# A change to a kernel

A Trainium2 kernel in raw Bass. Each change is traced through the code before it is run; then its result is given, and at the end why.

## The inputs

From the reference program:

~~~python
kernel_name = 'mk_adj_ffn_d1_adj_r2_23b90b'
~~~

The reference program's inputs, by name, type and shape:

~~~text
x: float32 [3327, 128]
adj: float32 [3327, 3327]
L0_gnn_gat_W: float32 [3, 128, 128]
L0_gnn_gat_a: float32 [3, 256, 1]
L0_gnn_edge_Wih: float32 [384, 128]
L0_gnn_edge_Whh: float32 [384, 128]
L0_gnn_edge_bih: float32 [384]
L0_gnn_edge_bhh: float32 [384]
L0_gnn_node_Wih: float32 [384, 128]
L0_gnn_node_Whh: float32 [384, 128]
L0_gnn_node_bih: float32 [384]
L0_gnn_node_bhh: float32 [384]
L0_ffn_Wr: float32 [128, 8]
L0_ffn_br: float32 [8]
L0_ffn_ln_g: float32 [8, 128]
L0_ffn_ln_b: float32 [8, 128]
L0_ffn_W1: float32 [8, 128, 512]
L0_ffn_b1: float32 [8, 512]
L0_ffn_W2: float32 [8, 512, 128]
L0_ffn_b2: float32 [8, 128]
~~~

## The kernel

This version passes the check below. Parts that the changes do not touch are left out, as marked.

~~~python
from contextlib import ExitStack
import concourse.bass as bass
import numpy as np
from concourse import mybir
F32 = mybir.dt.float32
BF16 = mybir.dt.bfloat16
U32 = mybir.dt.uint32
I32 = mybir.dt.int32
ALU = mybir.AluOpType
ACT = mybir.ActivationFunctionType
AX = mybir.AxisListType
P = 128
NODES = 3327
TILES = (NODES + P - 1) // P
ROWS = TILES * P
PAD = ROWS - 1
D = 128
HEADS = 3
ALPHA = 0.2
NEG_INF = -9000000000000000.0
EPS = 1e-05
U = 2 * HEADS
PARTS = 3
TW = D + 2 * HEADS + 2
SEG = 4
QUAD = 32
SEG_FIRST = [0, 7, 14, 20, 26]
SEG_COLS = 7 * P
SEG_CAP = P + QUAD
CHUNKS = SEG_CAP * SEG // P
SLOTS = CHUNKS * P
ROUNDS = SEG_CAP // 8
UCOLS = PARTS * U + 1
BUFS = 4
DEPTH = 6
ZBUFS = 3
LOOPED = TILES // BUFS * BUFS
ZC = HEADS * SLOTS
HR = HEADS * P
GB = 416
GBLOCKS = ROWS // GB
EXPERTS = 8
HID = 512
HC = HID // P
TOP = 2
BLOCKS_E = TILES + 1
SPARE = EXPERTS
STEPS = -(-(TOP * TILES + EXPERTS - 1) // 6) * 6
XW = D + 2
XBUFS = 6
WBUFS = 3
SCAN = 16
class Chain:
    def __init__(self, eng, sem):
        self.eng, self.sem, self.base, self.n, self.turn, self.per = eng, sem, 0, 0, None, 0
    def loop(self, turn, per):
        self.base, self.n, self.turn, self.per = self.base + self.n, 0, turn, per
    def done(self, turns):
        assert self.n == self.per, (self.n, self.per)
        self.base, self.n, self.turn = self.base + turns * self.per, 0, None
    def link(self, ins):
        self.n += 1
        ins.then_inc(self.sem, 1)
        count = self.base + self.n
        if self.turn is not None:
            count = self.turn * self.per + count
        self.eng.wait_ge(self.sem, count)
def gnn_moe(nc, x, adjT, diag, gatW, gatWT, gata, gruw, grub, Wr, br, lng, lnb, W1, b1, W2, b2, out, dbg=None):
    adj_chunks = adjT.rearrange("(c p) r -> c p r", p=P)
    adj_rows = adjT.rearrange("c (t r) -> (c t) r", r=P)
    table = nc.dram_tensor("neighbour_table", (ROWS, TW), F32, kind="Internal").ap()
    BLOCKS = EXPERTS * BLOCKS_E + SPARE
    slots = nc.dram_tensor("slots", (BLOCKS * P, XW), F32, kind="Internal").ap()
    slot_blocks = slots.rearrange("(b p) w -> b p w", p=P)
    expert_out = nc.dram_tensor("expert_out", (TOP * ROWS + 2 * SPARE * P, D), F32, kind="Internal").ap()
    with ExitStack() as ctx:
        def sb(name, shape, dt=F32):
            return ctx.enter_context(nc.sbuf_tensor(name, shape, dt))
        def sem(name):
            return ctx.enter_context(nc.semaphore(name))
# ... lines 81 to 85 left out
        ident = sb("ident", [P, P])
# ... lines 87 to 108 left out
        WORK = 13312
# ... lines 110 to 116 left out
        V = sb("V", [P, U])
# ... lines 118 to 122 left out
        crel = sb("crel", [P, TILES, CHUNKS])
        idx_tab = sb("idx_tab", [P, TILES, CHUNKS], U32)
        idx_adj = sb("idx_adj", [P, TILES, CHUNKS], U32)
        coliota = sb("coliota", [P, P])
# ... lines 127 to 131 left out
        with ExitStack() as c1:
            def ps(name, shape, dt=F32):
                return c1.enter_context(nc.psum_tensor(name, shape, dt))
            def sem1(name):
                done_with.append(c1.enter_context(nc.semaphore(name)))
                return done_with[-1]
# ... lines 138 to 148 left out
            with nc.Block() as block:
                @block.sync
                def _(sp):
                    sp.dma_start(xs[:], x.rearrange("(t p) d -> p t d", p=P)).then_inc(x_in, 16)
                    sp.dma_start(gatWT_s[:], gatWT).then_inc(gw_in, 16)
                    sp.dma_start(gata_s[:], gata).then_inc(gw_in, 16)
                    for dst, src in ((dg, diag), (gatW_s, gatW), (gruw_s, gruw), (grub_s, grub), (Wr_s, Wr),
                                     (lng_s, lng), (lnb_s, lnb), (W1_s, W1), (b1_s, b1), (W2_s, W2), (b2_s, b2)):
                        sp.dma_start(dst[:], src).then_inc(w_in, 16)
                    sp.dma_start(br_s[:], br.partition_broadcast(P)).then_inc(w_in, 16)
                    for b in range(BUFS):
                        sp.dma_start(at[b], adj_chunks[b, :, :]).then_inc(at_in[b], 16)
                    sp.wait_ge(w_in, 16 * 12)
                @block.gpsimd
                def _(pool):
                    pool.memset(ident[:], 0.0).then_inc(iotas, 1)
                    pool.memset(identb[:], 0.0).then_inc(iotas, 1)
                    pool.memset(notid[:], 1.0).then_inc(iotas, 1)
# ... lines 167 to 203 left out
                def _(act):
                    act.wait_ge(centred, 1)
                    act.activation(sq, h, ACT.Square).then_inc(squared, 1)
                    act.wait_ge(vared, 1)
                    act.activation(stat[:, 4, :], stat[:, 3, :], ACT.Sqrt).then_inc(stdev, 1)
                    for g, (t0, n) in enumerate(groups):
                        act.wait_ge(group_T, g + 1)
                        act.copy(hT[:, t0 * P:(t0 + n) * P], psT[g % 2][:, 0:n * P]).then_inc(hT_ready, 1)
# ... lines 212 to 231 left out
        with ExitStack() as c2:
            def ps(name, shape, dt=F32):
                return c2.enter_context(nc.psum_tensor(name, shape, dt))
            def sem2(name):
                return c2.enter_context(nc.semaphore(name))
# ... lines 237 to 240 left out
            TREE = 3
            with nc.Block() as block:
                def over_chunks(eng, step):
                    with eng.Fori(0, LOOPED // BUFS) as i:
                        for b in range(BUFS):
                            step(i * BUFS + b, b)
                    for c in range(LOOPED, TILES):
                        step(c, c - LOOPED)
                @block.sync
                def _(sp):
                    def load(c, b):
                        sp.wait_ge(pos_ready, c + 1)
                        sp.wait_ge(sgn_ready, c + 1)
                        src = adj_chunks[c + BUFS:c + BUFS + 1, :, :] if isinstance(c, int) else \
                            adj_chunks[bass.ds(c + BUFS, 1), :, :]
                        sp.dma_start(at[b], src.rearrange("o p r -> p (o r)")).then_inc(at_in[b], 16)
                    with sp.Fori(0, LOOPED // BUFS - 1) as i:
                        for b in range(BUFS):
                            load(i * BUFS + b, b)
                    for c in range(LOOPED - BUFS, TILES - BUFS):
                        load(c, c % BUFS)
                @block.gpsimd
                def _(pool):
                    def step(c, b):
                        turn = c // BUFS if isinstance(c, int) else None
                        if turn is None:
                            pool.wait_ge(at_in[b], (c - b) * (16 // BUFS) + 16)
                        else:
                            pool.wait_ge(at_in[b], 16 * turn + 16)
                        dblock = at[b][:, bass.ds(c * P, P)]
                        pool.tensor_tensor(out=dblock, in0=dblock, in1=notid[:], op=ALU.mult).then_inc(undiag, 1)
                    over_chunks(pool, step)
                @block.vector
                def _(dve):
                    def step(c, b):
                        dve.wait_ge(undiag, c + 1)
                        dve.wait_ge(pe_used, c + 1)
                        dve.tensor_scalar(pos[b % 2], at[b], 0.0, None, ALU.is_gt).then_inc(pos_ready, 1)
                        dve.wait_ge(pos_ready, c + 1)
                        src, w, o = pos[b % 2].rearrange("p (t r) -> p t r", r=P), P, 0
                        for k in range(TREE):
                            w //= 2
                            dst = anyw[:, o:o + TILES * w].rearrange("p (t r) -> p t r", r=w)
                            o += TILES * w
                            dve.tensor_tensor(out=dst, in0=src[:, :, 0:w], in1=src[:, :, w:2 * w],
                                              op=ALU.max).then_inc(tree, 1)
                            dve.wait_ge(tree, c * TREE + k + 1)
                            src = dst
                        dve.tensor_reduce(out=anyc[:, bass.ds(c, 1), :].rearrange("p o t -> p (o t)"), in_=src,
                                          axis=AX.X, op=ALU.max).then_inc(any_done, 1)
                    over_chunks(dve, step)
                @block.scalar
                def _(act):
                    def step(c, b):
                        act.wait_ge(undiag, c + 1)
                        act.wait_ge(pe_used, c + 1)
                        act.activation(sgn[b % 2], at[b], ACT.Sign).then_inc(sgn_ready, 1)
                    over_chunks(act, step)
# ... lines 299 to 304 left out
                    def step(c, b):
                        parts = uparts[:, bass.ds(c, 1), :].rearrange("p o u -> p (o u)")
                        for bank, mask, ready in ((psP, pos, pos_ready), (psS, sgn, sgn_ready)):
                            pe.wait_ge(ready, c + 1)
                            for t in range(TILES):
                                last = pe.matmul(bank[:, t, :], mask[b % 2][:, t * P:(t + 1) * P], parts,
                                                 start=False, stop=False, skip_group_check=True)
                        last.then_inc(pe_used, 1)
# ... lines 313 to 333 left out
            with nc.Block() as block:
                @block.sync
                def _(sp):
                    sp.wait_ge(e_ready, 1)
                    sp.dma_start(table.rearrange("(t p) w -> p t w", p=P), tab[:]).then_inc(stored, 16)
                    sp.wait_ge(stored, 16)
                @block.gpsimd
                def _(pool):
                    pool.iota(keyiota, pattern=[[1, SEG_COLS]], base=1, channel_multiplier=0,
                              allow_small_or_imprecise_dtypes=True).then_inc(made, 1)
                    pool.iota(tileiota, pattern=[[1, TILES], [0, CHUNKS]], base=0, channel_multiplier=0,
                              allow_small_or_imprecise_dtypes=True).then_inc(made, 1)
                @block.vector
                def _(dve):
# ... lines 348 to 353 left out
                    ch.link(dve.memset(keys[64:P, 6 * P:7 * P], 0.0))
                    dve.tensor_scalar(anyb[:, :, 0:TILES], anyc[:], 0.0, None, ALU.is_gt).then_inc(any_t, 1)
                    by_part = "p t (k u) -> p t u k"
                    for k, bank in enumerate((psP, psS)):
# ... lines 358 to 381 left out
                    ch.link(dve.tensor_tensor(out=leftf, in0=left[:, 0:1], in1=counts2, op=ALU.max))
                    dve.tensor_scalar(leftf, leftf, 0.0, None, ALU.is_gt).then_inc(over, 1)
                    ch.link(dve.tensor_scalar(padz, top, 0.0, segb[:, 1:2], ALU.is_equal, ALU.mult))
                    dve.scalar_tensor_tensor(out=lists, in0=top, scalar=segb[:, 0:1], in1=padz, op0=ALU.add,
# ... lines 386 to 396 left out
                def _(pe):
# ... lines 398 to 406 left out
                    pe.wait_ge(lists_ready, 1)
                    pe.transpose(psI[:, 0:P], lists[:, 0:P], ident[:])
                    for s in range(SEG):
                        q = slice(s * QUAD, (s + 1) * QUAD)
                        last = pe.matmul(psI[q, P:SEG_CAP], lists[q, P:SEG_CAP], ident[q, q], start=True, stop=True)
                    last.then_inc(lists_ps, 1)
        with ExitStack() as c4:
            def ps(name, shape, dt=F32):
                return c4.enter_context(nc.psum_tensor(name, shape, dt))
            def sem4(name):
                return c4.enter_context(nc.semaphore(name))
            o = 0
            def carve(*shape):
                nonlocal o
                n = 1
                for s in shape:
                    n *= s
                v = work[:, o:o + n]
                o += n
                return v
            ga = [carve(SLOTS).rearrange("p (k r) -> p k r", k=CHUNKS) for _ in range(DEPTH)]
            z = [carve(ZC).rearrange("p (k i r) -> p k i r", k=CHUNKS, i=HEADS) for _ in range(ZBUFS)]
            offs = carve(SLOTS)
            tree = carve(HR * 2)
            mdiag = carve(HR)
            rdiag = carve(HR)
            rdenb = carve(HR)
            rden = carve(HEADS)
            negm = carve(HEADS)
            assert o <= WORK, o
            tabf = tab[:].rearrange("p t w -> p (t w)")
            gt = [tabf[:, b * CHUNKS * TW:(b + 1) * CHUNKS * TW].rearrange("p (k w) -> p k w", k=CHUNKS)
                  for b in range(DEPTH - 1)] + [gts[:, 0]]
            stage = sb("stage", [P, DEPTH, 2, CHUNKS], U32)
            zT = ps("zT", [P, 512])
            mB = ps("mB", [P, 512])
            psD = ps("psD", [P, 512])
            rB = ps("rB", [P, 512])
            psN = [ps(f"psN{k}", [P, 512]) for k in range(2)]
            psM = [ps(f"psM{k}", [P, 512]) for k in range(2)]
            (staged, idx_seen, az_ready, offs_ready, z_ready, tree_c, top_ready, topT_ready, negm_ready, diag_ready,
             mB_ready, s_ready, exp_ready, den_ready, mul_ready, num_ready, rden_ready, rdiag_ready, rB_ready,
             rdenb_ready, evac_heads, evac_sum) = (
                 sem4(n) for n in (
                     "staged", "idx_seen", "az_ready", "offs_ready", "z_ready", "tree_c", "top_ready",
                     "topT_ready", "negm_ready", "diag_ready", "mB_ready", "s_ready", "exp_ready", "den_ready",
                     "mul_ready", "num_ready", "rden_ready", "rdiag_ready", "rB_ready",
                     "rdenb_ready", "evac_heads", "evac_sum"))
            gathered = [sem4(f"gathered{b}") for b in range(DEPTH)]
            PER_GATHER = 16 * 2 * CHUNKS
            class Tile:
                def __init__(self, t, buf, turn):
                    self.t, self.b, self.turn, self.n = t, buf % DEPTH, turn + buf // DEPTH, buf
                def exists(self):
                    return not isinstance(self.t, int) or 0 <= self.t < TILES
                def plus(self, d):
                    return Tile(self.t + d, self.n + d, self.turn - self.n // DEPTH)
            HEAD_TILES = 2
            TURNS = (TILES - HEAD_TILES - 1) // DEPTH
            def pipeline(eng, step, drain):
                for t in range(HEAD_TILES):
                    step(Tile(t, t, 0))
                with eng.Fori(0, TURNS) as i:
                    for b in range(HEAD_TILES, HEAD_TILES + DEPTH):
                        step(Tile(i * DEPTH + b, b, i))
                for t in range(HEAD_TILES + TURNS * DEPTH, TILES + drain):
                    step(Tile(t, t, 0))
            def sparse_pool(pool):
                def step(x):
                    t, b = x.t, x.b
                    pool.wait_ge(num_ready, t + 1)
                    for w, lst in enumerate((idx_tab, idx_adj)):
                        pool.tensor_copy(stage[:, b, w, :], lst[:, bass.ds(t, 1), :].rearrange(
                            "p o k -> p (o k)")).then_inc(staged, 1)
                    pool.wait_ge(staged, 2 * t + 2)
                    pool.sem_inc(idx_seen, 1)
                    for k in range(CHUNKS):
                        pool.indirect_dma_start(
                            out=ga[b][:, k, :], out_offset=None, in_=adj_rows,
                            in_offset=bass.IndirectOffsetOnAxis(ap=stage[:, b, 1, k:k + 1], axis=0),
                        ).then_inc(gathered[b], 16)
                        pool.indirect_dma_start(
                            out=gt[b][:, k, :], out_offset=None, in_=table,
                            in_offset=bass.IndirectOffsetOnAxis(ap=stage[:, b, 0, k:k + 1], axis=0),
                        ).then_inc(gathered[b], 16)
                pipeline(pool, step, 0)
            def sparse_vector(dve):
                def fill(x):
                    dve.wait_ge(gathered[x.b], x.turn * PER_GATHER + PER_GATHER)
                    for k in range(CHUNKS):
                        last = dve.scalar_tensor_tensor(
                            out=ga[x.b][:, k, :], in0=coliota[:],
                            scalar=crel[:, bass.ds(x.t, 1), k:k + 1].rearrange("p o k -> p (o k)"),
                            in1=ga[x.b][:, k, :], op0=ALU.not_equal, op1=ALU.mult)
                    last.then_inc(az_ready, 1)
                    dve.wait_ge(az_ready, x.t + 1)
                    dve.tensor_scalar(offs, ga[x.b].rearrange("p k r -> p (k r)"), 0.0, NEG_INF, ALU.is_equal,
                                      ALU.mult).then_inc(offs_ready, 1)
                def top(x):
                    dve.wait_ge(z_ready, x.t + 1)
                    zz = z[x.b % ZBUFS].rearrange("p k i r -> p (k i r)")
                    pairs = zz[:, 0:4 * HR].rearrange("p (two n) -> p two n", two=2)
                    dve.tensor_tensor(out=tree, in0=pairs[:, 0], in1=pairs[:, 1], op=ALU.max).then_inc(tree_c, 1)
                    dve.wait_ge(tree_c, 2 * x.t + 1)
                    dve.tensor_tensor(out=tree[:, 0:HR], in0=tree[:, 0:HR], in1=tree[:, HR:2 * HR],
                                      op=ALU.max).then_inc(tree_c, 1)
                    dve.wait_ge(tree_c, 2 * x.t + 2)
                    dve.tensor_tensor(out=tree[:, 0:HR], in0=tree[:, 0:HR], in1=zz[:, 4 * HR:5 * HR],
                                      op=ALU.max).then_inc(top_ready, 1)
                def highest(x):
                    dve.wait_ge(topT_ready, x.t + 1)
                    dve.tensor_reduce(out=negm, in_=zT[:, 0:HR].rearrange("p (i s) -> p i s", i=HEADS), axis=AX.X,
                                      op=ALU.max, negate=True).then_inc(negm_ready, 1)
                    dve.wait_ge(negm_ready, x.t + 1)
                    for j in range(HEADS):
                        last = dve.tensor_scalar(mdiag[:, j * P:(j + 1) * P], ident[:], negm[:, j:j + 1], None,
                                                 ALU.mult)
                    last.then_inc(diag_ready, 1)
                def below(x):
                    dve.wait_ge(mB_ready, x.t + 1)
                    flat = z[x.b % ZBUFS].rearrange("p k i r -> p k (i r)")
                    dve.tensor_tensor(out=flat, in0=flat, in1=mB[:, 0:HR].unsqueeze(1).to_broadcast(
                        [P, CHUNKS, HR]), op=ALU.add).then_inc(s_ready, 1)
                def times_adj(x):
                    dve.wait_ge(den_ready, x.t + 1)
                    dve.tensor_tensor(out=z[x.b % ZBUFS], in0=z[x.b % ZBUFS],
                                      in1=ga[x.b].unsqueeze(2).to_broadcast([P, CHUNKS, HEADS, P]),
                                      op=ALU.mult).then_inc(mul_ready, 1)
                def inverse(x):
                    dve.wait_ge(den_ready, x.t + 1)
                    dve.reciprocal(rden, psD[:, 0:HEADS]).then_inc(rden_ready, 1)
                    dve.wait_ge(rden_ready, x.t + 2)
                    dve.wait_ge(rB_ready, x.t + 1)
                    for j in range(HEADS):
                        last = dve.tensor_scalar(rdiag[:, j * P:(j + 1) * P], ident[:], rden[:, j:j + 1], None,
                                                 ALU.mult)
                    last.then_inc(rdiag_ready, 1)
                def normalize(x):
                    dve.wait_ge(rdenb_ready, x.t + 2)
                    dve.wait_ge(num_ready, x.t + DEPTH + 1)
                    dve.tensor_tensor(out=num[:, 0:HEADS, bass.ds(x.t * P, P)],
                                      in0=psN[x.b % 2][:, 0:HR].rearrange("p (i r) -> p i r", i=HEADS),
                                      in1=rdenb.rearrange("p (i r) -> p i r", i=HEADS),
                                      op=ALU.mult).then_inc(evac_heads, 1)
                dve.sem_inc(rden_ready, 1)
                dve.sem_inc(evac_heads, 2)
                fill(Tile(0, 0, 0))
                def step(x):
                    for f, d in ((top, 0), (fill, 1), (highest, 0), (inverse, -1), (normalize, -2), (times_adj, -1),
                                 (below, 0)):
                        if x.plus(d).exists():
                            f(x.plus(d))
                pipeline(dve, step, 2)
            def sparse_scalar(act):
                def fill(x):
                    act.wait_ge(offs_ready, x.t + 1)
                    for k in range(CHUNKS):
                        for j in range(HEADS):
                            last = act.activation(z[x.b % ZBUFS][:, k, j, :], offs[:, k * P:(k + 1) * P], ACT.Identity,
                                                  bias=gt[x.b][:, k, D + j:D + j + 1])
                    last.then_inc(z_ready, 1)
                def exponential(x):
                    act.wait_ge(s_ready, x.t + 1)
                    act.activation(z[x.b % ZBUFS], z[x.b % ZBUFS], ACT.Exp).then_inc(exp_ready, 1)
                def support(x):
                    act.wait_ge(num_ready, x.t + DEPTH + 1)
                    act.copy(num[:, HEADS, bass.ds(x.t * P, P)], psM[x.b % 2][:, 0:P]).then_inc(evac_sum, 1)
                def inverse(x):
                    act.wait_ge(rB_ready, x.t + 2)
                    act.wait_ge(evac_heads, x.t + 2)
                    act.copy(rdenb, rB[:, 0:HR]).then_inc(rdenb_ready, 1)
                act.sem_inc(evac_sum, 2)
                act.sem_inc(rdenb_ready, 1)
                fill(Tile(0, 0, 0))
                def step(x):
                    for f, d in ((support, -2), (fill, 1), (inverse, -1), (exponential, 0)):
                        if x.plus(d).exists():
                            f(x.plus(d))
                pipeline(act, step, 2)
            def sparse_tensor(pe):
                pe.sem_inc(num_ready, DEPTH)
                pe.sem_inc(rB_ready, 1)
                def sums(x):
                    pe.wait_ge(exp_ready, x.t + 1)
                    pe.wait_ge(rden_ready, x.t + 1)
                    for j in range(HEADS):
                        for k in range(CHUNKS):
                            last = pe.matmul(psD[:, j:j + 1], z[x.b % ZBUFS][:, k, j, :], ones[:, 0:1], start=(k == 0),
                                             stop=(k == CHUNKS - 1))
                    last.then_inc(den_ready, 1)
                def spread_inverse(x):
                    pe.wait_ge(rdiag_ready, x.t + 1)
                    pe.wait_ge(rdenb_ready, x.t + 1)
                    pe.matmul(rB[:, 0:HR], ones[:], rdiag, start=True, stop=True).then_inc(rB_ready, 1)
                def transposed(x):
                    pe.wait_ge(top_ready, x.t + 1)
                    for j in range(HEADS):
                        last = pe.transpose(zT[:, j * P:(j + 1) * P], tree[:, j * P:(j + 1) * P], ident[:])
                    last.then_inc(topT_ready, 1)
                def spread(x):
                    pe.wait_ge(diag_ready, x.t + 1)
                    pe.matmul(mB[:, 0:HR], ones[:], mdiag, start=True, stop=True).then_inc(mB_ready, 1)
                def products(x):
                    pe.wait_ge(mul_ready, x.t + 1)
                    pe.wait_ge(evac_heads, x.t + 1)
                    pe.wait_ge(evac_sum, x.t + 1)
                    for k in range(CHUNKS):
                        hk = gt[x.b][:, k, 0:D]
                        pe.matmul(psN[x.b % 2][:, 0:HR], hk, z[x.b % ZBUFS][:, k].rearrange("p i r -> p (i r)"),
                                  start=(k == 0), stop=(k == CHUNKS - 1))
                        last = pe.matmul(psM[x.b % 2][:, 0:P], hk, ga[x.b][:, k, :],
                                         start=(k == 0), stop=(k == CHUNKS - 1))
                    last.then_inc(num_ready, 1)
                def step(x):
                    for f, d in ((transposed, 0), (sums, -1), (spread, 0), (spread_inverse, -1), (products, -1)):
                        if x.plus(d).exists():
                            f(x.plus(d))
                pipeline(pe, step, 1)
            o = 0
            rglob = carve(ROWS)
            da, dz, dE, dB = carve(P), carve(HR), carve(HR), carve(4 * P)
            dt_ = carve(TW)
            doffs, dmsk, dsc = carve(P), carve(P), carve(6 * HEADS).rearrange("p (s i) -> p s i", i=HEADS)
            diota = carve(TILES)
            eT = [mB]
            HIGHEST, SUM, PRODUCT = range(3)
            PASSES = (HIGHEST, SUM, PRODUCT)
            LINKS = (6, 6, 7)
# ... lines 635 to 639 left out
            def dense_sync(sp):
                with sp.Fori(0, TILES) as t:
                    for p in PASSES:
                        s = ds_[p]
                        with sp.Fori(0, TILES) as c:
                            sp.wait_ge(d_free, (t * len(PASSES) + p) * TILES + c + 1)
                            sp.dma_start(da, adj_chunks[bass.ds(c, 1), :, bass.ds(t * P, P)].rearrange(
                                "o p r -> p (o r)")).then_inc(s["d_in"], 16)
                            sp.dma_start(dt_, table.rearrange("(c p) w -> c p w", p=P)[bass.ds(c, 1), :, :].rearrange(
                                "o p w -> p (o w)")).then_inc(s["d_in"], 16)
            def dense_pool(pool):
                pool.iota(rglob, pattern=[[1, ROWS]], base=0, channel_multiplier=0,
                          allow_small_or_imprecise_dtypes=True).then_inc(d_iota, 1)
                pool.iota(diota, pattern=[[P, TILES]], base=0, channel_multiplier=1,
                          allow_small_or_imprecise_dtypes=True).then_inc(d_iota, 1)
            def dense_vector(dve):
                negc, negall, denc, denall, rdall = (dsc[:, k, :] for k in range(5))
                az = dB[:, HEADS * P:4 * P]
                dve.sem_inc(d_free, 1)
                dve.wait_ge(d_iota, 2)
                with dve.Fori(0, TILES) as t:
# ... lines 661 to 670 left out
                            def link(ins):
                                count[0] += 1
                                ins.then_inc(s["d_link"], 1)
                                dve.wait_ge(s["d_link"], n * LINKS[p] + count[0])
# ... lines 675 to 758 left out
                def either(eng, dense, sparse):
                    crowded = eng.value_load(flag[0:1, 0:1], min_val=0, max_val=P)
                    with eng.If(crowded > 0):
                        if dense:
                            dense(eng)
                        else:
                            eng.nop()
                    with eng.Else():
                        if sparse:
                            sparse(eng)
                        else:
                            eng.nop()
                @block.sync
                def _(sp):
                    either(sp, dense_sync, None)
                @block.gpsimd
                def _(pool):
                    either(pool, dense_pool, sparse_pool)
                @block.vector
                def _(dve):
                    either(dve, dense_vector, sparse_vector)
                @block.scalar
                def _(act):
                    either(act, dense_scalar, sparse_scalar)
                @block.tensor
                def _(pe):
                    either(pe, dense_tensor, sparse_tensor)
        with ExitStack() as c5:
            def ps(name, shape, dt=F32):
                return c5.enter_context(nc.psum_tensor(name, shape, dt))
            def sem5(name):
                return c5.enter_context(nc.semaphore(name))
# ... lines 791 to 799 left out
            with nc.Block() as block:
                @block.gpsimd
                def _(pool):
                    for used in done_with:
                        pool.sem_clear(used)
# ... lines 805 to 809 left out
                        def heads(cols):
                            for j in range(HEADS):
                                last = pe.matmul(gates[1][0][:, 0:GB], gatW_s[:, j, :], num[:, j, cols],
                                                 start=(j == 0), stop=(j == HEADS - 1))
                            last.then_inc(es_ps, 1)
# ... lines 815 to 831 left out
                def _(act):
                    act.sem_inc(rz_ready, 1)
                    act.wait_ge(bias_c, 1)
                    with act.Fori(0, GBLOCKS) as i:
# ... lines 836 to 838 left out
                        for c in range(2):
# ... lines 840 to 842 left out
                            act.activation(zg[c], gates[c][1][:, 0:GB], ACT.Sigmoid,
                                           bias=gbias[:, c, 1:2]).then_inc(rz_ready, 1)
                            act.wait_ge(t_ready, 2 * i + c + 3)
                            act.activation(ng[c], tg[c], ACT.Tanh, bias=grub_s[:, 2 * c, 2:3]).then_inc(n_ready, 1)
                @block.vector
                def _(dve):
# ... lines 849 to 894 left out
        def small_part(*shape):
            nonlocal so
            n = int(np.prod(shape))
            v = small[:, so:so + n]
            so += n
            assert ROWS + so <= WORK
            names = "abcd"[:len(shape)]
            return v.rearrange(f"p ({' '.join(names)}) -> p {' '.join(names)}",
                               **dict(zip(names, shape))) if len(shape) > 1 else v
# ... lines 904 to 925 left out
        with ExitStack() as c6:
            def ps(name, shape, dt=F32):
                return c6.enter_context(nc.psum_tensor(name, shape, dt))
            def sem6(name):
                return c6.enter_context(nc.semaphore(name))
# ... lines 931 to 934 left out
            TE = TILES * EXPERTS
# ... lines 936 to 939 left out
            NG = len(groups)
# ... lines 941 to 948 left out
            with nc.Block() as block:
                @block.sync
                def _(sp):
                    sp.wait_ge(spare_ready, 3)
                    sp.dma_start(slot_blocks[EXPERTS * BLOCKS_E:BLOCKS, :, :].rearrange("b p w -> p b w"),
                                 filling[:, SPARE:2 * SPARE, :]).then_inc(spare_sent, 16)
                    sp.wait_ge(spare_sent, 16)
                @block.gpsimd
                def _(pool):
                    def iota(out, pattern, base, channel, sem):
                        pool.iota(out, pattern=pattern, base=base, channel_multiplier=channel,
                                  allow_small_or_imprecise_dtypes=True).then_inc(sem, 1)
# ... lines 961 to 969 left out
                    pool.wait_ge(eio, 9)
                    pool.tensor_scalar(earlier, coliota[:], fill_first[:, 0:1], None, ALU.is_gt).then_inc(eio, 1)
                    pool.memset(filling[:, :, 0:D], 0.0).then_inc(spare_ready, 1)
                    pool.memset(filling[:, :, D + 1:XW], 0.0).then_inc(spare_ready, 1)
# ... lines 974 to 983 left out
                    for t in range(TILES):
                        for k in range(TOP):
                            pool.indirect_dma_start(
                                out=slots, out_offset=bass.IndirectOffsetOnAxis(
                                    ap=slot_i[:, k * TILES + t:k * TILES + t + 1], axis=0),
                                in_=sent[k][:, t, :], in_offset=None).then_inc(sent_done, 16)
                    pool.wait_ge(fill_ready, 1)
                    pool.sem_inc(ready_seen, 1)
                    for e in range(EXPERTS):
                        pool.indirect_dma_start(
                            out=slots, out_offset=bass.IndirectOffsetOnAxis(ap=fill_i[:, e:e + 1], axis=0),
                            in_=filling[:, e, :], in_offset=None).then_inc(sent_done, 16)
                    pool.wait_ge(sent_done, 16 * (TOP * TILES + EXPERTS))
                @block.tensor
# ... lines 998 to 1061 left out
                def _(dve):
# ... lines 1063 to 1112 left out
                    for k in range(TOP):
                        dve.tensor_copy(sent[k][:, :, D + 1:XW], w12[:, 2 + k, :].unsqueeze(2)).then_inc(
                            slots_ready, 1)
                    ch.link(dve.tensor_tensor(out=chosen2, in0=chosen, in1=w12[:, 2:4, :].unsqueeze(3).to_broadcast(
# ... lines 1117 to 1159 left out
        with ExitStack() as c7:
            def ps(name, shape, dt=F32):
                return c7.enter_context(nc.psum_tensor(name, shape, dt))
            def sem7(name):
                return c7.enter_context(nc.semaphore(name))
            o = 0
            def part(n):
                nonlocal o
                o += n
                assert o <= WORK
                return work[:, o - n:o]
# ... lines 1171 to 1184 left out
            GT = 7
# ... lines 1186 to 1190 left out
            FIRST = 3
            def steps(eng, step):
                for s in range(-1, FIRST):
                    step(s, s, 0)
                with eng.Fori(0, TURNS7) as i:
                    for n in range(FIRST, FIRST + XBUFS):
                        step(i * XBUFS + n, n, i)
                for s in range(FIRST + TURNS7 * XBUFS, STEPS + 1):
                    step(s, s, 0)
            def there(s):
                return not isinstance(s, int) or 0 <= s < STEPS
            def above(eng, sem, count):
                if not isinstance(count, int) or count > 0:
                    eng.wait_ge(sem, count)
            with nc.Block() as block:
                @block.sync
                def _(sp):
                    def load(s, b):
                        no = sp.value_load(plan[0:1, 1, s:s + 1] if isinstance(s, int) else
                                           plan[0:1, 1, bass.ds(s, 1)], min_val=0, max_val=BLOCKS - 1)
                        sp.dma_start(xl[b], slot_blocks[bass.ds(no, 1), :, :].rearrange("o p w -> p (o w)")
                                     ).then_inc(x_in[b], 16)
# ... lines 1213 to 1234 left out
                def _(pool):
                    with pool.Fori(0, STEPS // XBUFS) as i:
                        for b in range(XBUFS):
                            pool.wait_ge(y_scaled, i * XBUFS + b + 1)
                            pool.sem_inc(y_seen, 1)
                            pool.indirect_dma_start(
                                out=expert_out, out_offset=bass.IndirectOffsetOnAxis(
                                    ap=xl[b][:, D:D + 1].bitcast(U32), axis=0),
                                in_=ysc[b], in_offset=None).then_inc(y_out[b], 16)
                @block.tensor
                def _(pe):
                    def step(s, n, turn):
                        if there(s + 1):
                            b = (n + 1) % XBUFS
                            pe.wait_ge(x_in[b], (turn + (n + 1) // XBUFS) * 16 + 16)
                            above(pe, xT_ready, s)
                            pe.transpose(psX[(n + 1) % 2][:, 0:P], xl[b][:, 0:D], ident[:]).then_inc(T_ps, 1)
                        if there(s):
                            pe.wait_ge(w_ready, s * 3 + 3)
                            pe.wait_ge(xT_ready, s + 1)
                            above(pe, h_ready, s - 1)
                            for c in range(HC):
                                last = pe.matmul(psH[n % 2][:, c * P:(c + 1) * P],
                                                 w1c[n % WBUFS][:, c * P:(c + 1) * P], xT[n % 2],
                                                 start=True, stop=True)
                            last.then_inc(h_ps, 1)
                        if there(s - 1):
                            m = n - 1
                            pe.wait_ge(h_ready, s)
                            above(pe, y_scaled, s - 2)
                            for c in range(HC):
                                last = pe.matmul(psY[m % 2][:, 0:D], act_h[m % 2][:, c, :], w2c[m % WBUFS][:, c, :],
                                                 start=(c == 0), stop=(c == HC - 1))
                            last.then_inc(y_ps, 1)
                    steps(pe, step)
                @block.scalar
                def _(act):
                    def step(s, n, turn):
                        if there(s):
                            above(act, y_ps, s - 1)
                            act.wait_ge(h_ps, s + 1)
                            for c in range(HC):
                                last = act.activation(act_h[n % 2][:, c, :], psH[n % 2][:, c * P:(c + 1) * P],
                                                      ACT.Gelu, bias=b1c[n % WBUFS][:, c:c + 1])
                            last.then_inc(h_ready, 1)
                    steps(act, step)
                @block.vector
                def _(dve):
                    def step(s, n, turn):
                        if there(s + 1):
                            no = dve.value_load(plan[0:1, 0, s + 1:s + 2] if isinstance(s, int) else
                                                plan[0:1, 0, bass.ds(s + 1, 1)], min_val=0, max_val=EXPERTS - 1)
                            w = (n + 1) % WBUFS
                            above(dve, y_ps, s - 1)
                            dve.tensor_copy(w1c[w].unsqueeze(1), W1_s[:, bass.ds(no, 1), :]).then_inc(w_ready, 1)
                            dve.tensor_copy(w2c[w], W2_s[:, bass.ds(no * HC, HC), :]).then_inc(w_ready, 1)
                            dve.tensor_copy(b1c[w], b1g[:, bass.ds(no * HC, HC)]).then_inc(w_ready, 1)
                            dve.wait_ge(T_ps, s + 2)
                            above(dve, h_ps, s)
                            dve.tensor_copy(xT[(n + 1) % 2], psX[(n + 1) % 2][:, 0:P]).then_inc(xT_ready, 1)
                        if there(s - 1):
                            b = (n - 1) % XBUFS
                            dve.wait_ge(y_ps, s)
                            dve.tensor_scalar(ysc[b], psY[(n - 1) % 2][:, 0:D], xl[b][:, D + 1:XW], None,
                                              ALU.mult).then_inc(y_scaled, 1)
# ... lines 1300 to 1307 left out
def kernel(**inputs):
# ... lines 1309 to 1323 left out
    bias = [g[n] for n in ("edge_bih", "edge_bhh", "node_bih", "node_bhh")]
# ... lines 1325 to 1336 left out
    for name, a in laid.items():
        a = np.ascontiguousarray(a)
        arrays[f"in_{name}"] = a
        args.append(nc.dram_tensor(f"in_{name}", a.shape, _mybir.dt.from_np(a.dtype), kind="ExternalInput").ap())
    args.append(nc.dram_tensor("out_0", (NODES, D), _mybir.dt.float32, kind="ExternalOutput").ap())
# ... lines 1342 to 1345 left out
~~~

## The check

Each version is built for the chip and then run in the instruction-level simulator with its race detector on. The run must end, and the outputs must be finite and agree with the reference within bounds. A version can fail by a data race, a semaphore race, a deadlock, NaN or inf, wrong values, a read of memory that it has not written, or a refusal by the build. The simulator fills memory that was never written with NaN and refuses most reads of bytes that still belong to an earlier tile.

## Change 1, to the kernel above

~~~diff
--- before.py
+++ after.py
@@ -462,6 +462,7 @@
                 def plus(self, d):
                     return Tile(self.t + d, self.n + d, self.turn - self.n // DEPTH)
             HEAD_TILES = 2
+            LEAD = 2
             TURNS = (TILES - HEAD_TILES - 1) // DEPTH
             def pipeline(eng, step, drain):
                 for t in range(HEAD_TILES):
@@ -472,7 +473,7 @@
                 for t in range(HEAD_TILES + TURNS * DEPTH, TILES + drain):
                     step(Tile(t, t, 0))
             def sparse_pool(pool):
-                def step(x):
+                def gather(x):
                     t, b = x.t, x.b
                     pool.wait_ge(num_ready, t + 1)
                     for w, lst in enumerate((idx_tab, idx_adj)):
@@ -489,17 +490,21 @@
                             out=gt[b][:, k, :], out_offset=None, in_=table,
                             in_offset=bass.IndirectOffsetOnAxis(ap=stage[:, b, 0, k:k + 1], axis=0),
                         ).then_inc(gathered[b], 16)
-                pipeline(pool, step, 0)
+                def clear(x):
+                    pool.wait_ge(gathered[x.b], x.turn * PER_GATHER + PER_GATHER)
+                    for k in range(CHUNKS):
+                        pool.scalar_tensor_tensor(
+                            out=ga[x.b][:, k, :], in0=coliota[:],
+                            scalar=crel[:, bass.ds(x.t, 1), k:k + 1].rearrange("p o k -> p (o k)"),
+                            in1=ga[x.b][:, k, :], op0=ALU.not_equal, op1=ALU.mult).then_inc(az_ready, 1)
+                def step(x):
+                    for f, d in ((gather, 0), (clear, -LEAD)):
+                        if x.plus(d).exists():
+                            f(x.plus(d))
+                pipeline(pool, step, LEAD)
             def sparse_vector(dve):
                 def fill(x):
-                    dve.wait_ge(gathered[x.b], x.turn * PER_GATHER + PER_GATHER)
-                    for k in range(CHUNKS):
-                        last = dve.scalar_tensor_tensor(
-                            out=ga[x.b][:, k, :], in0=coliota[:],
-                            scalar=crel[:, bass.ds(x.t, 1), k:k + 1].rearrange("p o k -> p (o k)"),
-                            in1=ga[x.b][:, k, :], op0=ALU.not_equal, op1=ALU.mult)
-                    last.then_inc(az_ready, 1)
-                    dve.wait_ge(az_ready, x.t + 1)
+                    dve.wait_ge(az_ready, CHUNKS * x.t + CHUNKS)
                     dve.tensor_scalar(offs, ga[x.b].rearrange("p k r -> p (k r)"), 0.0, NEG_INF, ALU.is_equal,
                                       ALU.mult).then_inc(offs_ready, 1)
                 def top(x):
@@ -518,10 +523,10 @@
                     dve.tensor_reduce(out=negm, in_=zT[:, 0:HR].rearrange("p (i s) -> p i s", i=HEADS), axis=AX.X,
                                       op=ALU.max, negate=True).then_inc(negm_ready, 1)
                     dve.wait_ge(negm_ready, x.t + 1)
-                    for j in range(HEADS):
-                        last = dve.tensor_scalar(mdiag[:, j * P:(j + 1) * P], ident[:], negm[:, j:j + 1], None,
-                                                 ALU.mult)
-                    last.then_inc(diag_ready, 1)
+                    dve.tensor_tensor(
+                        out=mdiag.rearrange("p (i r) -> p i r", i=HEADS),
+                        in0=ident[:].unsqueeze(1).to_broadcast([P, HEADS, P]),
+                        in1=negm.unsqueeze(2).to_broadcast([P, HEADS, P]), op=ALU.mult).then_inc(diag_ready, 1)
                 def below(x):
                     dve.wait_ge(mB_ready, x.t + 1)
                     flat = z[x.b % ZBUFS].rearrange("p k i r -> p k (i r)")
@@ -537,10 +542,10 @@
                     dve.reciprocal(rden, psD[:, 0:HEADS]).then_inc(rden_ready, 1)
                     dve.wait_ge(rden_ready, x.t + 2)
                     dve.wait_ge(rB_ready, x.t + 1)
-                    for j in range(HEADS):
-                        last = dve.tensor_scalar(rdiag[:, j * P:(j + 1) * P], ident[:], rden[:, j:j + 1], None,
-                                                 ALU.mult)
-                    last.then_inc(rdiag_ready, 1)
+                    dve.tensor_tensor(
+                        out=rdiag.rearrange("p (i r) -> p i r", i=HEADS),
+                        in0=ident[:].unsqueeze(1).to_broadcast([P, HEADS, P]),
+                        in1=rden.unsqueeze(2).to_broadcast([P, HEADS, P]), op=ALU.mult).then_inc(rdiag_ready, 1)
                 def normalize(x):
                     dve.wait_ge(rdenb_ready, x.t + 2)
                     dve.wait_ge(num_ready, x.t + DEPTH + 1)
@@ -609,16 +614,20 @@
                 def products(x):
                     pe.wait_ge(mul_ready, x.t + 1)
                     pe.wait_ge(evac_heads, x.t + 1)
+                    for k in range(CHUNKS):
+                        last = pe.matmul(psN[x.b % 2][:, 0:HR], gt[x.b][:, k, 0:D],
+                                         z[x.b % ZBUFS][:, k].rearrange("p i r -> p (i r)"),
+                                         start=(k == 0), stop=(k == CHUNKS - 1))
+                    last.then_inc(num_ready, 1)
+                def support_products(x):
+                    pe.wait_ge(az_ready, CHUNKS * x.t + CHUNKS)
                     pe.wait_ge(evac_sum, x.t + 1)
                     for k in range(CHUNKS):
-                        hk = gt[x.b][:, k, 0:D]
-                        pe.matmul(psN[x.b % 2][:, 0:HR], hk, z[x.b % ZBUFS][:, k].rearrange("p i r -> p (i r)"),
+                        pe.matmul(psM[x.b % 2][:, 0:P], gt[x.b][:, k, 0:D], ga[x.b][:, k, :],
                                   start=(k == 0), stop=(k == CHUNKS - 1))
-                        last = pe.matmul(psM[x.b % 2][:, 0:P], hk, ga[x.b][:, k, :],
-                                         start=(k == 0), stop=(k == CHUNKS - 1))
-                    last.then_inc(num_ready, 1)
                 def step(x):
-                    for f, d in ((transposed, 0), (sums, -1), (spread, 0), (spread_inverse, -1), (products, -1)):
+                    for f, d in ((transposed, 0), (sums, -1), (spread, 0), (spread_inverse, -1),
+                                 (support_products, 0), (products, -1)):
                         if x.plus(d).exists():
                             f(x.plus(d))
                 pipeline(pe, step, 1)
~~~

### Trace

1. Hunks in order.
   - `LEAD = 2` is added.
   - The pool `step` is renamed `gather`.
   - A new pool `clear` multiplies `ga[b]` in place using `coliota` and `crel`. It waits `gathered[b]` and increments `az_ready` once per chunk. It runs two tiles behind `gather`, with drain `LEAD`.
   - Vector `fill` loses its `gathered` wait and its five multiplies, and waits `CHUNKS * x.t + CHUNKS`.
   - `mdiag` and `rdiag` are each built by one broadcast `tensor_tensor`.
   - Tensor `products` keeps psN and `num_ready`. The psM matmuls move to `support_products` at d = 0, waiting `az_ready` and `evac_sum`.

2. Constants. SEG_CAP = 160, so CHUNKS = 160*4/128 = 5. TILES = 3454//128 = 26. PER_GATHER = 160, and TURNS = 23//6 = 3. The head covers t = 0 and 1, the loop covers 2..19, and the tail starts at 20.

3. Do the pool tiles and turns come out right?
   - Head: `plus(-2)` gives t = -2 and -1. `exists()` is false, so only gathers 0 and 1 run.
   - Loop, i = 0, b = 2: gather(2), then clear of Tile(0, 0, 0) waits gathered[0] >= 160.
   - Loop, i = 1, b = 4: gather(10), and clear has t = 8, n = 2, turn 1, waiting gathered[2] >= 320. Tile 8 is the second user of slot 2, so this is right.
   - Loop, b = 7: clear has n = 5, turn i, slot 5.
   - Last loop trip: i = 2, b = 7 gathers 19 and clears 17.
   - Tail: t = 20..27. Gathers stop at 25, while clears run 18..25. All 26 tiles are cleared once, giving `az_ready` = 130.

4. Can another gather fill the `gathered[b]` count early? The next user of slot b is gather(x+6), issued on Pool after clear(x) at step x+2 has already waited. One turn's ten DMAs are the only ones in flight on that semaphore, and the threshold is their full sum. No other engine waits on it now. The count is unambiguous.

5. Removed wait: `fill` no longer waits `gathered`. Vector reads `ga` after `az_ready` >= 5x+5. Only Pool increments that semaphore, attached to the writing instructions, and Pool waited for both gathers of the tile first. The Trainium skill calls the engine queues of Vector, Scalar and GpSimd strict FIFO, but warns that the Q7 cores are not mutually ordered between consecutive Pool instructions. Each clear reads and writes only its own partitions and a different chunk k, so none depends on another core's output. The completion increment covers all eight cores. Scalar's reading of `gt[x.b]` as bias waits `offs_ready`, which follows that same chain.

6. Who wrote the inputs of `clear`? `coliota` and `crel` come from earlier blocks, the same tensors Vector used in the old code. `ga[x.b]` comes from the gathers just awaited. None of the three is in PSUM, so GpSimd may reach them. The output is in place at equal offsets, all in fp32. Could the build refuse `pool.scalar_tensor_tensor`? The Trainium skill does not say that this form is barred on GpSimd. Pool already runs `tensor_scalar` with a pointer scalar and a comparison, and `tensor_tensor` in place. The legality of the fused form is left with some doubt rather than proved.

7. Slot reuse: gather(x+6) overwrites `ga[b]` and `gt[b]`.
   - It waits `num_ready` >= x+7. That semaphore starts at 6, so this means products(x) finished.
   - products(x) waited mul_ready x+1, so times_adj(x), and Vector's earlier `offs` read with it, is behind it.
   - Scalar's `gt` read precedes z_ready(x), awaited by top(x) before that.
   - support_products(x) was issued in PE step x, one step before products(x), and the skill states matmuls complete in program order. Its reads of both buffers are therefore covered too.

8. Is `num_ready` still a true signal for psM? Scalar `support(x)` waits x+7, reached by products(x), later on PE than the psM group of x. For the write side, support_products(x) waits evac_sum >= x+1. The initial 2 plus supports 0..x-2 gives x+1, so bank x%2 has been emptied. For x = 0 and 1 the initial 2 suffices. For x = 2 the wait is 3, met by support(0), which needs num_ready 7 from products(0) in PE step 1. While psM[x%2] is written, Scalar may read only psM[(x-1)%2], which is a separate bank. products no longer waits evac_sum and no longer touches psM. psN keeps its `evac_heads` wait.

9. Does the earlier psM group create a cycle? PE step x waits for support(x-2), the first action of Scalar step x.
   - Scalar step x-1 before it needs rB from spread_inverse(x-2) and normalize(x-3). It also needs s_ready(x-1) from below(x-1), which rests on spread(x-1). All of these are served by PE step x-1 or earlier.
   - Vector step x has fill(x+1), which needs clear(x+1). That runs in Pool step x+3, after gather(x+3), needing num_ready >= x+4, i.e. products(x-3) in PE step x-2.
   - At the start, fill(0) needs clear(0) after gathers 0, 1 and 2, all free by the initial 6.
   - A middle trip, x = 10: fill(11) needs gather(13), waiting 14, which is products(7) in PE step 8. Already behind.
   - At the end, fill(25) runs in Vector step 24. It needs clear(25) in Pool step 27, which has no gather. PE's tail covers steps 20..26, with support_products(25) in step 25 and products(25) in step 26. No loop of waits exists.

10. Are the broadcast multiplies equal to the old loops? Output [128, 3, 128], block j = ident * negm[:, j]. The shapes agree, and both inputs are fp32 in SBUF from partition 0. `negm` is awaited through `negm_ready`, and `rden` through `rden_ready` >= x+2 (initial 1). Overwriting `mdiag` follows mB_ready(x-1), awaited in below(x-1). Overwriting `rdiag` follows rB_ready >= x+1, i.e. spread_inverse(x-1). Zeros of ident times finite values stay zero, and -9e15 is finite.

11. Are values kept? `offs` is computed from the cleared `ga`, times_adj reads the same data, and psM multiplies the same cleared `ga` by `gt`. psM and psN each keep start at k = 0 in their own banks, so splitting the interleave clears no foreign bits. No SBUF or semaphore is added. The omitted dense code runs in the other branch and is unchanged.

12. Weighing: no fault was found. The riskiest new access is the Pool in-place write of `ga[x.b]` against PE's early psM read, closed by `pe.wait_ge(az_ready, CHUNKS * x.t + CHUNKS)`; reuse is closed by `pool.wait_ge(num_ready, t + 1)`. What remains is the unproved acceptance of the fused operation on GpSimd. The forecast is a pass.

Verdict before the run: it passes the check (chance of passing: 82 in 100).

### Result

The version was refused by the build.

~~~text
ValueError: I-1374: Engine Pool is invalid for TensorScalarPtr instruction. Must be DVE. A scalar_tensor_tensor runs only on the Vector engine (DVE), and the compiler refuses the program. Use nc.vector.scalar_tensor_tensor
  line 504, in sparse_pool: pipeline(pool, step, LEAD)
  line 472, in pipeline: step(Tile(i * DEPTH + b, b, i))
  line 503, in step: f(x.plus(d))
  line 496, in clear: pool.scalar_tensor_tensor(
~~~

## Trying a fix

The build refuses `pool.scalar_tensor_tensor(` in `clear` (line 496): the instruction, named TensorScalarPtr, must run on DVE in this form. Change 1 moved it there from Vector. Lines 472, 503 and 504 are only its callers; step 6 left the form in doubt but accepted it. The repair needs Pool forms the passing kernel already uses: `tensor_scalar` with a pointer scalar, then in-place `tensor_tensor`. The mask between them needs SLOTS = 640 columns; the printed carves end at 12166, so 12806 of WORK = 13312 are used. Five masks and one multiply make six increments per tile, so the waits of `fill` and `support_products` must follow. Returning the operation to Vector would undo the move. No other printed Pool line uses this form.

~~~diff
--- before.py
+++ after.py
@@ -434,4 +434,5 @@
             rden = carve(HEADS)
             negm = carve(HEADS)
+            keep = carve(SLOTS)
             assert o <= WORK, o
             tabf = tab[:].rearrange("p t w -> p (t w)")
@@ -464,4 +465,5 @@
             HEAD_TILES = 2
             LEAD = 2
+            CLEARS = CHUNKS + 1
             TURNS = (TILES - HEAD_TILES - 1) // DEPTH
             def pipeline(eng, step, drain):
@@ -494,8 +496,12 @@
                     pool.wait_ge(gathered[x.b], x.turn * PER_GATHER + PER_GATHER)
                     for k in range(CHUNKS):
-                        pool.scalar_tensor_tensor(
-                            out=ga[x.b][:, k, :], in0=coliota[:],
-                            scalar=crel[:, bass.ds(x.t, 1), k:k + 1].rearrange("p o k -> p (o k)"),
-                            in1=ga[x.b][:, k, :], op0=ALU.not_equal, op1=ALU.mult).then_inc(az_ready, 1)
+                        pool.tensor_scalar(
+                            keep[:, k * P:(k + 1) * P], coliota[:],
+                            crel[:, bass.ds(x.t, 1), k:k + 1].rearrange("p o k -> p (o k)"),
+                            None, ALU.not_equal).then_inc(az_ready, 1)
+                    pool.wait_ge(az_ready, CLEARS * x.t + CHUNKS)
+                    flat = ga[x.b].rearrange("p k r -> p (k r)")
+                    pool.tensor_tensor(out=flat, in0=flat, in1=keep, op=ALU.mult).then_inc(az_ready, 1)
+                    pool.wait_ge(az_ready, CLEARS * x.t + CLEARS)
                 def step(x):
                     for f, d in ((gather, 0), (clear, -LEAD)):
@@ -505,5 +511,5 @@
             def sparse_vector(dve):
                 def fill(x):
-                    dve.wait_ge(az_ready, CHUNKS * x.t + CHUNKS)
+                    dve.wait_ge(az_ready, CLEARS * x.t + CLEARS)
                     dve.tensor_scalar(offs, ga[x.b].rearrange("p k r -> p (k r)"), 0.0, NEG_INF, ALU.is_equal,
                                       ALU.mult).then_inc(offs_ready, 1)
@@ -621,5 +627,5 @@
                     last.then_inc(num_ready, 1)
                 def support_products(x):
-                    pe.wait_ge(az_ready, CHUNKS * x.t + CHUNKS)
+                    pe.wait_ge(az_ready, CLEARS * x.t + CLEARS)
                     pe.wait_ge(evac_sum, x.t + 1)
                     for k in range(CHUNKS):
~~~

Pool now runs only instruction kinds it already runs, though `ALU.not_equal` in its `tensor_scalar` is new. The wait at 6t + 5 orders the masks before the multiply; the wait at 6t + 6 protects `keep` before its reuse. Both consumers count the multiply, and `az_ready` ends at 156. No semaphore is added. Remaining risks are that comparison, the tail of `work`, which is likely free in this phase, and a fault hidden by the early refusal. A pass is likely. Chance of passing: 82 in 100.

The patched version was refused by the build.

~~~text
AssertionError: tensor_scalar on nc.gpsimd: op0=not_equal and op1=bypass must each be one of bypass, add, subtract, mult, max, min, is_equal, is_gt, is_ge, is_le, is_lt, the Pool engine's TENSOR_SCALAR op set (neuron-cc: NCC_IXCG966 "Instruction engine check failed (Pool)"; a bit-vector op pair is a Vector-engine-only form there, NCC_IBIR766). not_equal and the bit-vector ops run on nc.vector.tensor_scalar; divide, pow, mod and abs_max on neither engine's tensor_scalar
  line 510, in sparse_pool: pipeline(pool, step, LEAD)
  line 474, in pipeline: step(Tile(i * DEPTH + b, b, i))
  line 509, in step: f(x.plus(d))
  line 498, in clear: pool.tensor_scalar(
~~~

### A second try, on top of the first

The first fault is gone, but the patch fell short: the mask operation it brought in is itself refused. The new message names the `pool.tensor_scalar(` of `clear` (line 498), with op0=not_equal and op1=bypass. Pool's set for this instruction has bypass and `is_equal` but no not_equal; that comparison was carried over from the Vector form. Lines 474, 509 and 510 are callers. The repair must give 0 where `coliota` equals `crel` and 1 elsewhere, from listed operations. `is_equal` against `crel` gives 1 on a match; a second `is_equal` against 0.0 turns that into 0 and any mismatch into 1. Both fit in the same instruction, so the counts of five masks and one multiply stay. `ALU.mult` in the Pool `tensor_tensor` already builds elsewhere.

~~~diff
--- before.py
+++ after.py
@@ -499,5 +499,5 @@
                             keep[:, k * P:(k + 1) * P], coliota[:],
                             crel[:, bass.ds(x.t, 1), k:k + 1].rearrange("p o k -> p (o k)"),
-                            None, ALU.not_equal).then_inc(az_ready, 1)
+                            0.0, ALU.is_equal, ALU.is_equal).then_inc(az_ready, 1)
                     pool.wait_ge(az_ready, CLEARS * x.t + CHUNKS)
                     flat = ga[x.b].rearrange("p k r -> p (k r)")
~~~

Both operations are on the list in the message, and (a == b) == 0.0 is exactly the old mask of ones and zeros. Instruction count, waits and the 640 columns of `keep` stay as they were. The new risk is a pointer scalar beside an immediate on Pool; Vector's `padz` line already mixes the two in the other order. Simulation has not yet been reached, so the tail of `work` and the reordered psM group remain untested. A pass is likely. Chance of passing: 83 in 100.

The patched version passed the check.

The run confirms the cure: `clear` builds on Pool and the outputs agree in simulation; the patched version was not run on a chip. The early psM group passed with it. The move is kept, but the fused form is given up for a mask of 640 columns. Pool also waits for its own multiply before the next gather; no run tested whether that wait is needed. The free tail of `work` was a guess at left-out lines.

## Why change 1 failed

The rule that decides the case is the build's: a fused `scalar_tensor_tensor` is accepted on the Vector engine alone. No semaphore count or memory order enters into it. Before the change the same operation stood in Vector's `fill`, so its engine was legal. The first try met a second rule, also the build's: Pool's `tensor_scalar` takes a shorter list of comparisons than Vector's, and `not_equal`, which is not on it, has to be made from operations that are, here two `is_equal`.

The trace in hindsight. Step 6 went wrong. It put the right question, "Could the build refuse `pool.scalar_tensor_tensor`?", and left it with "some doubt rather than proved"; step 12 turned that doubt into a forecast of a pass. Its support was two other instructions, and legality for each says nothing of the fused one. The first try repeated the slip one level down: `ALU.is_gt` on Pool did not vouch for `ALU.not_equal`.

The printed kernel gave only a hint: its `scalar_tensor_tensor` calls stand on `dve`. The rule had to be known as one of the build's.

The counts of steps 2 and 3 hold on a recount: CHUNKS = 5, TURNS = 3, 26 tiles cleared, with `az_ready` at 130 as changed and 156 as patched. Steps 4, 7, 8 and 9, on gather counts, slot reuse, psM and cycles, were first put to the simulator by the patched version, which passed with those lines kept.

To carry over. When a change moves an instruction to another engine, check that exact instruction, and each operation in it, against what the engine accepts before any ordering. `scalar_tensor_tensor` is accepted only on the Vector engine, whatever `tensor_scalar` and `tensor_tensor` may do on Pool, and Pool's `tensor_scalar` lacks `not_equal`.
